# A change to a kernel

A Trainium2 kernel in raw Bass. Each change is traced through the code before it is run; then its result is given, and at the end why.

## The inputs

The reference program's inputs, by name, type and shape:

~~~text
x: float32 [1250, 768]
src: int32 [20000]
dst: int32 [20000]
L0_gnn_W1: float32 [1024, 768]
L0_gnn_att_src1: float32 [8, 128]
L0_gnn_att_dst1: float32 [8, 128]
L0_gnn_b1: float32 [1024]
L0_gnn_W2: float32 [768, 1024]
L0_gnn_att_src2: float32 [1, 768]
L0_gnn_att_dst2: float32 [1, 768]
L0_gnn_b2: float32 [768]
L0_mix_ln1_g: float32 [768]
L0_mix_ln1_b: float32 [768]
L0_mix_qkv_w: float32 [768, 2304]
L0_mix_qkv_b: float32 [2304]
L0_mix_w_orf: float32 [12, 64, 384]
L0_mix_proj_w: float32 [768, 768]
L0_mix_proj_b: float32 [768]
L0_mix_ln2_g: float32 [768]
L0_mix_ln2_b: float32 [768]
L0_mix_fc1_w: float32 [768, 3072]
L0_mix_fc1_b: float32 [3072]
L0_mix_fc2_w: float32 [3072, 768]
L0_mix_fc2_b: float32 [768]
L0_ffn_P: float32 [8, 768, 16]
L0_ffn_C: float32 [8, 64, 16]
L0_ffn_W1: float32 [8, 64, 16, 32]
L0_ffn_b1: float32 [8, 64, 32]
L0_ffn_W2: float32 [8, 64, 32, 16]
L0_ffn_b2: float32 [8, 64, 16]
L0_ffn_G1: float32 [128, 256]
L0_ffn_g1b: float32 [256]
L0_ffn_G2: float32 [256, 768]
L0_ffn_g2b: float32 [768]
L1_gnn_W1: float32 [768, 768]
L1_gnn_a_src1: float32 [8, 96]
L1_gnn_a_dst1: float32 [8, 96]
L1_gnn_b1: float32 [768]
L1_gnn_W2: float32 [768, 768]
L1_gnn_a_src2: float32 [1, 768]
L1_gnn_a_dst2: float32 [1, 768]
L1_gnn_b2: float32 [768]
L1_mix_W_qkv: float32 [768, 2304]
L1_mix_W_proj: float32 [768, 768]
L1_mix_b_proj: float32 [768]
L1_mix_gamma: float32 [768]
L1_mix_beta: float32 [768]
L1_mix_random_features: float32 [256, 64]
L1_ffn_w_in: float32 [512, 768]
L1_ffn_g_in: float32 [768]
L1_ffn_w_out: float32 [768, 256]
L1_ffn_g_out: float32 [256]
~~~

## The kernel

This version passes the check below. Parts that the changes do not touch are left out, as marked.

~~~python
from contextlib import ExitStack, contextmanager
import numpy as np
import concourse.bass as bass
from concourse import mybir
F32 = mybir.dt.float32
BF16 = mybir.dt.bfloat16
F32R = mybir.dt.float32r
F16 = mybir.dt.float16
I32 = mybir.dt.int32
I16 = mybir.dt.int16
ACT = mybir.ActivationFunctionType
ALU = mybir.AluOpType
# ... lines 13 to 15 left out
D = 768
NT = 10
TP = N // NT
KB = D // 128
HEADS = 12
HD = D // HEADS
HP = HEADS // 2
CHUNKS = [(0, 512), (512, 512), (1024, N - 1024)]
# ... lines 24 to 29 left out
ES, ER, EM, EH = 8, 16, 64, 32
EJ = EM * EH // 128
NPART = [(0, 0), (1, 0), (0, 1), (1, 1), (2, 0), (0, 2)]
LOGGED = (1, 3, 5, 7)
PLAIN = tuple(t for t in range(NT) if t not in LOGGED)
EXTRA = 128
RELEASED, RELEASED_AT = {}, []
def new_semaphore(nc, name):
    num = min(nc.free_semaphores, key=lambda n: (RELEASED.get(n, -1), n))
    return nc.alloc_semaphore(name, num=num)
class Stage:
    def __init__(self, nc, name):
        self.nc, self.name, self.sems = nc, name, []
# ... lines 43 to 45 left out
    def sb(self, name, shape, dt=F32):
        return self.ctx.enter_context(self.nc.sbuf_tensor(f"{self.name}_{name}", shape, dt))
    def ps(self, name, shape, dt=F32):
        return self.ctx.enter_context(self.nc.psum_tensor(f"{self.name}_{name}", shape, dt))
    def sem(self, name):
        s = new_semaphore(self.nc, f"{self.name}_{name}")
        self.sems.append(s)
        return s
# ... lines 54 to 60 left out
class Chain:
    def __init__(self, eng, sem, base=0):
        self.eng, self.sem, self.base, self.n = eng, sem, base, 0
    def done(self, ins):
        self.n += 1
        return ins.then_inc(self.sem, 1)
    def wait(self):
        self.eng.wait_ge(self.sem, self.base + self.n)
# ... lines 69 to 71 left out
def tokens(ap2d):
    return ap2d.rearrange("(t p) d -> p t d", p=TP)
def move_rows(eng, to, of, sem):
    eng.dma_start(to[0:ROWS], of[0:ROWS]).then_inc(sem, 16)
    eng.dma_start(to[ROWS:TP], of[ROWS:TP]).then_inc(sem, 16)
# ... lines 77 to 84 left out
    for _ in range(n):
        pe.matmul(bank[:, 0:256].rearrange("p (a n) -> p a n", a=2), ident[:], ident[:].unsqueeze(1).to_broadcast([128, 2, 128]),
                  start=True, stop=True)
class Edges:
    COLS, SLOTS = 8, 2
    def __init__(self, nc, sb, keys_d, adj_flat):
        self.nc, self.keys_d, self.adj_flat = nc, keys_d, adj_flat
        self.chunks = EC // self.COLS
        self.zero = sb("edge_zero", [TP, N // 2])
        self.key = sb("edge_key", [TP, EC])
        self.keys = sb("edge_keys", [TP, self.SLOTS, self.COLS * TP])
        self.weight = sb("edge_weight", [TP, TP], BF16)
        self.spare = sb("edge_spare", [TP, 1])
        self.off, self.val = sb("edge_off", [TP, EC], I32), sb("edge_val", [TP, EC])
        self.cleared = new_semaphore(nc, "edge_cleared")
        self.keys_ld = [new_semaphore(nc, f"edge_keys_ld{u}") for u in range(self.SLOTS)]
        self.cleared_n = 0
# ... lines 102 to 115 left out
    def __init__(self, nc, name, sb):
        self.room = sb(f"{name}_room", [128, NT * D])
        self.x = self.room[0:TP, :].rearrange("p (t d) -> p t d", t=NT)
        self.stored, self.stored_n = new_semaphore(nc, f"{name}_stored"), 32 * (NT // 2)
class EdgeCounts:
    def __init__(self, S, edges):
        self.edges, cols = edges, edges.COLS
        self.keys, self.keys_ld = edges.keys, edges.keys_ld
        self.total = S.sb("total", [TP, 2, cols])
        self.offset = S.sb("offset", [TP, 2, cols])
        self.summed, self.placed, self.ready = S.sem("edge_summed"), S.sem("edge_placed"), S.sem("edge_ready")
        self.added = [S.sem("added0"), S.sem("added1")]
        S.sems.append(edges.cleared)
        S.sems.extend(edges.keys_ld)
    def load(self, sp, k, u):
        sp.wait_ge(self.summed, (k - self.edges.SLOTS + 1) * self.edges.COLS)
        self.edges.load_keys(sp, k, u)
    def count(self, dve, k, u, nth):
        edges, cols = self.edges, self.edges.COLS
        own = bass.ds(k * cols, cols)
# ... lines 136 to 182 left out
        x_ld, gains_ld, low_ld, loaded = [S.sem(f"x_ld{g}") for g in range(pairs)], S.sem("gains_ld"), S.sem("low_ld"), S.sem("loaded")
# ... lines 184 to 333 left out
    def __init__(self, nc, name, sb, w_d):
        self.w, self.w_d = sb(f"{name}_w", [128, 2, KB, 128]), w_d
        self.loaded = new_semaphore(nc, f"{name}_first_ld")
    def load(self, sp):
        for k, c in enumerate((0, D)):
            sp.dma_start(self.w[:, k], kblocks(self.w_d)[:, :, c:c + 128]).then_inc(self.loaded, 16)
def performer_stage(nc, name, ident, y_parts, first, w_d, bias_cols, vbias_d, feat_d, per_head, m, scale, eps, out_d, edges=None, late=None, scan=None):
    mb_n = m // 128
    per = 512 // m
# ... lines 343 to 353 left out
    with Stage(nc, name) as S:
# ... lines 355 to 380 left out
        w_ld, w_high, w_split, o_st = S.sem("w_ld"), S.sem("w_high"), S.sem("w_split"), S.sem("o_st")
# ... lines 382 to 396 left out
        with nc.Block(no_gpsimd_drain=True) as block:
# ... lines 398 to 419 left out
                def store(g):
                    sp.wait_ge(o_kept, g * 4 + 5)
                    move_rows(sp, tokens(out_d)[:, :, bass.ds(g * 128, 128)], o[:], o_st)
# ... lines 423 to 465 left out
                def values(i, split):
                    g = i * 2
                    pe.wait_ge(w_split, split)
                    if not isinstance(i, int):
                        pe.wait_ge(exp_done, g * units + 1)
                    for t in range(NT):
                        if t >= 4 and t % 2 == 0:
                            pe.wait_ge(lo_done, g * 6 + 3 + t // 2 - 1)
                        for kb in range(KB):
                            for n, (yp, wp) in enumerate(passes):
                                ins = pe.matmul(wide[0:TP, phi_banks[t // 2], t % 2 * 256:t % 2 * 256 + 256],
                                                y_parts[yp][:, kb, t * TP:(t + 1) * TP], v_parts[wp][:, :, kb, :],
                                                start=(kb == 0 and n == 0), stop=(kb == KB - 1 and n == 2))
                        if t % 2 == 1:
                            ins.then_inc(v_proj, 1)
# ... lines 481 to 640 left out
            def _(dve):
# ... lines 642 to 658 left out
                def keep_values(i, first_bank=0, end=NT // 2):
                    for b in range(first_bank, end):
                        dve.wait_ge(v_proj, i * 5 + b + 1)
                        got = wide[0:TP, phi_banks[b], :].rearrange("p (t x c) -> p t x c", t=2, x=4)
                        to = v[:, 2 * b:2 * b + 2, :, 0:HD]
# ... lines 664 to 800 left out
class Shifts:
    def __init__(self, S, ident, heads, a_s, a_d, mx, a_s08, a_s02, shift_d, tps):
        self.ident, self.heads, self.shift_d, self.tps = ident, heads, shift_d, tps
        self.cols = a_s, a_d, mx, a_s08, a_s02
        self.m = S.sb("m", [TP, heads, NT])
        self.shift = S.sb("shift", [TP, 2, heads, NT])
        self.rows = S.sb("shift_rows", [heads * NT, 2, TP])
        self.chain, self.ready = S.sem("shift_chain"), S.sem("shift_ready")
        self.turned, self.kept, self.stored = S.sem("shift_turned"), S.sem("shift_kept"), S.sem("shift_stored")
    def make(self, dve):
        a_s, a_d, mx, a_s08, a_s02 = self.cols
        m, shift = self.m, self.shift
        steps_done = Chain(dve, self.chain)
        steps_done.done(dve.tensor_tensor(mx[:], mx[:], a_d[:], ALU.add))
        steps_done.done(dve.tensor_scalar(a_s02[:], a_s[:], 0.2, None, ALU.mult))
        steps_done.done(dve.tensor_scalar(a_s08[:], a_s[:], 0.8, None, ALU.mult))
        steps_done.wait()
        steps_done.done(dve.scalar_tensor_tensor(out=m[:], in0=mx[:], scalar=0.2, in1=mx[:], op0=ALU.mult, op1=ALU.max))
        steps_done.wait()
        dve.tensor_tensor(shift[:, 0], a_d[:], m[:], ALU.subtract).then_inc(self.ready, 1)
        dve.scalar_tensor_tensor(out=shift[:, 1], in0=a_d[:], scalar=0.2, in1=m[:],
                                 op0=ALU.mult, op1=ALU.subtract).then_inc(self.ready, 1)
# ... lines 823 to 827 left out
    def keep(self, dve):
        for r in range(2):
            dve.wait_ge(self.turned, r + 1)
            dve.tensor_copy(self.rows[:, r, :], self.tps(r)[0:self.heads * NT, 0:TP]).then_inc(self.kept, 1)
    def store(self, sp):
        sp.wait_ge(self.kept, 2)
        sp.dma_start(self.shift_d[:, 0:self.heads * N].rearrange("r (a n) -> a r n", n=TP), self.rows[:]).then_inc(self.stored, 16)
class FirstShift:
    def __init__(self, nc, name, sh, shift_d):
        self.sh, self.shift_d = sh, shift_d
        self.loaded = [new_semaphore(nc, f"{name}_first_sh_ld{u}") for u in range(2)]
    def load(self, sp):
# ... lines 840 to 849 stand in the diff
    first_of = {t0: p for p, (t0, _) in enumerate(pieces)}
    half = D // 2
    turns = [("a", 0)]
# ... lines 853 to 857 left out
    with Stage(nc, name) as S:
# ... lines 859 to 875 left out
        split, full_ready = S.sem("split"), S.sem("full_ready")
        xn_ld, x_ld = ([S.sem(f"{s}{p}") for p in range(len(pieces))] for s in ("xn_ld", "x_ld"))
        a_ld = [S.sem(f"a_ld{t}") for t in range(NT)]
        w_ld, bias_ld = [S.sem(f"w_ld{kb}") for kb in range(KB)], S.sem("bias_ld")
        centred = S.sem("centred")
        w_high, w_split, a_high, a_split = (S.sem(s) for s in ("w_high", "w_split", "a_high", "a_split"))
        rows_ld, chain = S.sem("rows_ld"), S.sem("chain")
# ... lines 883 to 889 stand in the diff
        shifts = Shifts(S, ident, *shift_of, lambda r: tps[:, r, KB * 128:KB * 128 + 128]) if shift_of is not None else None
        with nc.Block(no_gpsimd_drain=True) as block:
            @block.sync
            def _(sp):
                def load_tiles(to, src_d, sem, p):
                    tiles = slice(*pieces[p])
                    move_rows(sp, to[:, tiles, :], tokens(src_d)[:, tiles, :], sem[p])
                def load_a(t):
                    move_rows(sp, a[:, t, :], attn_d[t * TP:(t + 1) * TP, :], a_ld[t])
                def load_w(kb):
                    sp.dma_start(w[:, kb, :], w_d[kb * 128:(kb + 1) * 128, :]).then_inc(w_ld[kb], 16)
# ... lines 901 to 916 left out
                if shifts is not None:
                    shifts.store(sp)
                load_tiles(h, xn_d, xn_ld, 1)
                sp.wait_ge(w_split, KB)
                load_tiles(x, x_d, x_ld, 1)
                for t in range(5, NT):
                    load_a(t)
                load_tiles(h, xn_d, xn_ld, 2)
                load_tiles(x, x_d, x_ld, 2)
# ... lines 926 to 933 stand in the diff
                        move_rows(sp, tokens(sum_d)[:, t - 1:t + 1, :], late.tiles[:], late.stored)
# ... lines 935 to 942 stand in the diff
                    n = nth[kind, t]
                    if kind == "y":
                        pe.wait_ge(normed, t + 1)
# ... lines 946 to 959 left out
                for t in range(NT):
# ... lines 961 to 965 left out
                    for kb in range(KB):
                        if t == 0:
                            pe.wait_ge(w_split, kb + 1)
# ... lines 969 to 982 left out
            def _(act):
# ... lines 984 to 990 left out
                def keep_a(t):
# ... lines 992 to 995 left out
                    act.copy(aT_hi[:, t % 2], turned_a(t)).then_inc(a_high, 1)
                def high_w(kb):
                    act.wait_ge(w_ld[kb], 16)
# ... lines 999 to 1029 left out
            def _(dve):
# ... lines 1031 to 1063 left out
                def total(t):
# ... lines 1065 to 1068 left out
                    else:
# ... lines 1070 to 1073 left out
                        to = late.tiles[:, t - NT + 2, :] if late is not None and t >= NT - 2 else x[:, t, :]
# ... lines 1075 to 1103 left out
def fc1_stage(nc, ident, yT, w_d, bias_cols, hidden, mask_d, rows_d, mx, next_cols, next_d, counts_d, logs_d):
# ... lines 1105 to 1109 left out
    with Stage(nc, "fc1") as S:
# ... lines 1111 to 1115 left out
        w_ld = [S.sem("w_ld0"), S.sem("w_ld1")]
        bias_ld, w_high, w_split, done, kept = (S.sem(s) for s in ("bias_ld", "w_high", "w_split", "done", "kept"))
        scan = MaxScan(S, mask_d, rows_d, 8, mx, room)
        next_st = S.sem("next_st")
        counts, log, absent = S.sb("counts", [TP, N], I16), S.sb("log", [TP, N]), S.sb("absent", [TP, N])
        counts_ld, at_least_one, absent_set, logged, log_ready, log_st = (S.sem(s) for s in (
            "counts_ld", "at_least_one", "absent_set", "logged", "log_ready", "log_st"))
        with nc.Block(no_gpsimd_drain=True) as block:
            @block.sync
            def _(sp):
                sp.dma_start(bias[:], bias_cols).then_inc(bias_ld, 16)
                def load(g, u):
                    sp.dma_start(w[:, u], kblocks(w_d)[:, :, bass.ds(g * 128, 128)]).then_inc(w_ld[u], 16)
# ... lines 1129 to 1230 left out
class LateSums:
    SLOTS = 4
    def __init__(self, nc, acc):
        self.acc = acc
        self.stored = [new_semaphore(nc, f"late_sums_st{u}") for u in range(self.SLOTS)]
    def wait(self, sp):
        for u in range(self.SLOTS):
            sp.wait_ge(self.stored[u], 32 * len(range(u, NT, self.SLOTS)))
def fc2_stage(nc, hidden, w_d, bias_d, more_bias_d, sum_d, ahead, ident, shift_of, first, late, expert_parts):
    groups = [(0, 4), (4, 3), (7, 3)]
    kb_n = 4 * KB
    steps = [(g, k) for g in range(len(groups)) for k in range(kb_n)]
    WR, HL, AS = 4, 3, LateSums.SLOTS
    wide, half = 4 * TP, D // 2
    with Stage(nc, "fc2") as S:
# ... lines 1246 to 1251 left out
        w_ld = [S.sem(f"w_ld{u}") for u in range(WR)]
        acc_ld = [S.sem(f"acc_ld{u}") for u in range(AS)]
        bias_ld, bias_ready, based, ahead_ld = (S.sem(s) for s in ("bias_ld", "bias_ready", "based", "ahead_ld"))
        w_high, w_split, x_high, x_split, step_done, o_done, summed = (S.sem(s) for s in (
# ... lines 1256 to 1263 left out
        def wait_step(eng, i):
            g, k = steps[i]
            if k == kb_n - 1:
                eng.wait_ge(o_done, sum(groups[g]))
            else:
                eng.wait_ge(step_done, g * (kb_n - 1) + k + 1)
        with nc.Block(no_gpsimd_drain=True) as block:
            @block.sync
            def _(sp):
                def load_acc(t):
                    if t >= AS:
                        sp.wait_ge(stored[t % AS], 32 * (t // AS))
                    move_rows(sp, acc[:, t % AS, :], sum_d[t * TP:(t + 1) * TP, :], acc_ld[t % AS])
                def store(t):
                    sp.wait_ge(summed, t + 1)
                    move_rows(sp, sum_d[t * TP:(t + 1) * TP, :], acc[:, t % AS, :], stored[t % AS])
                for i, (g, k) in enumerate(steps):
                    if i >= WR:
# ... lines 1282 to 1290 stand in the diff
                        move_rows(sp, more[:], row_bcast(more_bias_d, TP), bias_ld)
                    if i == kb_n + WR:
                        sp.wait_ge(x_split, kb_n)
                    if i >= kb_n + WR and i % 4 == 0 and i // 4 - KB - 1 < len(ahead):
                        move_rows(sp, *ahead[i // 4 - KB - 1], ahead_ld)
                    if i == 42:
                        shifts.store(sp)
# ... lines 1298 to 1300 left out
                    if k == 6 and g:
                        for t in range(sum(groups[g - 1]) - groups[g - 1][1], sum(groups[g - 1])):
                            store(t)
# ... lines 1304 to 1306 left out
                for t in range(groups[-1][0], NT):
                    store(t)
                sp.wait_ge(shifts.stored, 16)
                sp.wait_ge(ahead_ld, 32 * len(ahead))
# ... lines 1311 to 1317 stand in the diff
                for i, (g, k) in enumerate(steps):
                    t0, tn = groups[g]
                    u = i % HL
# ... lines 1321 to 1325 left out
                    pe.wait_ge(w_split, i + 1)
# ... lines 1327 to 1343 left out
            def _(act):
                for i, (g, k) in enumerate(steps):
# ... lines 1346 to 1349 left out
                    act.copy(x_hi[:, u, 0:tn * TP], rows_of(g, k)).then_inc(x_high, 1)
                    act.wait_ge(w_ld[i % WR], 16 * (i // WR + 1))
                    act.copy(w_hi[:, u, :], w[:, i % WR, :]).then_inc(w_high, 1)
# ... lines 1353 to 1389 left out
class Counts:
    SLOTS = 3
    def __init__(self, adj_d, mask_d, counts_d):
        self.adj_d, self.mask_d, self.counts_d = adj_d, mask_d, counts_d
def gat_project_stage(nc, name, ident, x_d, k, act_kind, bias_d, w_d, heads, width, asrc_d, adst_d, h, a_s, a_d, rows_d,
                      ahead=(), h_d=None, ternary=None, edges=None, first=None):
    kb_n = k // 128
# ... lines 1397 to 1399 left out
    hh = max(heads // 2, 1)
    with Stage(nc, name) as S:
# ... lines 1402 to 1414 left out
        ahead_ld, h_st = S.sem("ahead_ld"), S.sem("h_st")
        if h is None:
            h = S.sb("h", [TP, NT, heads, width + 1])
        w_ld, att_ld, bias_ld = [S.sem(f"w_ld{u}") for u in range(ws)], S.sem("att_ld"), S.sem("bias_ld")
        w_high, w_split, x_high = S.sem("w_high"), S.sem("w_split"), S.sem("x_high")
# ... lines 1420 to 1423 left out
        if edges is not None:
            slots = edges.SLOTS
            adj = S.sb("adj", [TP, slots, 2, N])
            mask = S.sb("mask", [TP, NT, N], BF16)
            counts = S.sb("counts", [TP, N], I16)
# ... lines 1429 to 1723 left out
class Ternary:
    def __init__(self, win_d, wout_d, rounded_d, wmean):
        self.weights = ((win_d, KB, 2 * wout_d.shape[0]), (wout_d, wout_d.shape[0] // 128, D))
        self.rounded_d, self.wmean = rounded_d, wmean
class BitRows:
    def __init__(self, sb, ternary, gin_d):
        self.weights, self.wmean, self.rounded_d = ternary.weights, ternary.wmean, ternary.rounded_d
        self.gin_d = gin_d
        self.quantised = [sb(f"w{k}q", [128, kb_n, cols], BF16) for k, (_, kb_n, cols) in enumerate(self.weights)]
        self.q = sb("q", [TP, NT, D], BF16)
        self.amax = sb("amax", [TP, NT])
class MaxScan:
    def __init__(self, S, mask, rows_d, heads, mx, room=None, slots=2, base=0):
        self.base = base
        self.rows_d, self.heads, self.mx, self.slots = rows_d, heads, mx, slots
        self.mask_d = None if len(mask.shape) == 3 else mask
        if room is not None:
            self.mask, self.row, self.sums = room
        else:
            self.mask = mask if self.mask_d is None else S.sb("mask", [TP, NT, N], BF16)
            self.row = S.sb("row", [TP, slots, N])
            self.sums = S.sb("sums", [TP, 2, N], BF16)
        self.top = S.sb("top", [TP, 2, NT])
        self.mask_ld, self.row_ld = S.sem("mask_ld"), [S.sem("row_ld0"), S.sem("row_ld1")]
        self.top_done, self.scanned, self.paced = S.sem("top_done"), S.sem("scanned"), S.sem("paced")
    def load(self, eng):
        for hd in range(self.heads):
            u = hd % self.slots
            if hd >= self.slots:
                eng.wait_ge(self.top_done, (hd - self.slots + 1) * NT)
            move_rows(eng, self.row[:, u, :], row_bcast(self.rows_d[hd * N:(hd + 1) * N], TP), self.row_ld[u])
            if hd == 0 and self.mask_d is not None:
                move_rows(eng, self.mask[:], tokens(self.mask_d), self.mask_ld)
# ... lines 1757 to 1761 left out
    def tiles(self, dve, hd, u, d0, d1):
        for d in range(d0, d1):
            dve.tensor_tensor_reduce(self.sums[:, d % 2, :], self.mask[:, d, :], self.row[:, u, :], 1.0, NEG,
# ... lines 1765 to 1767 left out
                dve.nop().then_inc(self.paced, 1)
    def finish(self, dve, hd, u):
        dve.tensor_copy(self.mx[:, bass.ds(hd, 1), :], self.top[:, u:u + 1, :]).then_inc(self.scanned, 1)
    def head(self, dve, hd, u, n):
# ... lines 1772 to 1778 stand in the diff
    PR, LEAD = NT // 2, 5
    np_, nl = len(PLAIN), len(LOGGED)
    order = [0, 2, 1, 4, 3, 6, 5, 8, 7, 9]
    pos = {s: k for k, s in enumerate(order)}
    with Stage(nc, name) as S:
        h = S.sb("h", [TP, NT, heads, w])
# ... lines 1785 to 1789 left out
        o = [S.sb("o", [TP, NT, per]), ahead.last]
        ops = S.ps("ops", [128, 2, 4, 512])
        sh_ld, o_st = first.loaded, [S.sem("o_st0"), S.sem("o_st1")]
        S.sems.extend(first.loaded)
        if late is not None:
# ... lines 1795 to 1800 stand in the diff
        def wait_weights(eng, hd, s):
            if s in LOGGED:
                eng.wait_ge(p_logged, hd * nl + nl + LOGGED.index(s) + 1)
            else:
                eng.wait_ge(p_done, hd * np_ + np_ + PLAIN.index(s) + 1)
        with nc.Block(no_gpsimd_drain=True) as block:
            @block.sync
            def _(sp):
                for u in range(2):
                    sp.nop().then_inc(o_st[u], 32)
                def load(hd, u):
                    for r in range(2):
# ... lines 1813 to 1835 stand in the diff
                    sp.wait_ge(late.stored, 32)
                for u in range(2):
                    sp.wait_ge(o_st[u], 32 * (heads // 2) + 32 - 32 * u)
            @block.gpsimd
            def _(pool):
                def mask(hd):
                    for n, s in enumerate(LOGGED):
                        pool.wait_ge(u_done, hd * NT + s + 1)
                        for r0, r1 in ((0, ROWS), (ROWS, TP)):
                            pool.dma_start(e[r0:r1, s, :], logs_d[n, r0:r1, :], accum_op=ALU.add).then_inc(masked[n], 16)
# ... lines 1846 to 1848 left out
            def _(act):
                def keep_out(hd, u, t):
                    b = t // 3
                    if t == 0:
                        act.wait_ge(rden_ready, hd + 1)
                        act.wait_ge(o_st[u], (hd - u) * 16 + 32)
                    act.activation(o[u][:, t, :], ops[0:TP, u, b, t % 3 * w:t % 3 * w + per], ACT.Copy,
                                   scale=rden[:, t:t + 1]).then_inc(o_kept, 1)
                def body(hd, last=None):
                    for k, s in enumerate(order):
                        if s in LOGGED:
                            act.wait_ge(masked[LOGGED.index(s)], hd * 32 + 32)
                            act.wait_ge(p_used, hd * NT + pos[s] + PR + 1)
                            act.activation(p[:, pos[s] % PR, :], e[:, s, :], ACT.Exp,
                                           bias=a_s02[:, bass.ds(hd, 1), s]).then_inc(p_logged, 1)
                        else:
                            act.wait_ge(u_done, hd * NT + s + 1)
                            act.activation(e[:, s, :], e[:, s, :], ACT.Exp,
                                           bias=a_s02[:, bass.ds(hd, 1), s]).then_inc(e_done, 1)
# ... lines 1868 to 1880 left out
            def _(dve):
# ... lines 1882 to 1904 left out
                def weights(hd, u, last=None, more=True):
                    for s in range(NT):
                        if s == 3 and last is not None:
                            scales(*last)
                        if isinstance(hd, int) and hd == 0:
                            for n in begin[s]:
                                ahead_of(hd, u, n, more)
                        else:
                            ahead_of(hd, u, s + LEAD, more)
# ... lines 1914 to 1919 stand in the diff
                with dve.Fori(0, heads // 2 - 1) as i:
                    for u in range(2):
                        weights(i * 2 + u + 1, 1 - u, (i * 2 + u, u))
                weights(heads - 1, 1, (heads - 2, 0), more=False)
                scales(heads - 1, 1)
            @block.tensor
            def _(pe):
# ... lines 1927 to 1941 left out
                pe.wait_ge(o_kept, heads * NT + NT)
                keep_warm(pe, ops[:, 0, 0, :], ident, 6)
class OneHeadIn:
    def __init__(self, nc, name, k, width, bias_d, w_d, asrc_d, adst_d):
        self.nc, self.name, self.kb_n, self.ctx, self.w_ctx = nc, name, k // 128, ExitStack(), ExitStack()
        self.last, self.stored_n = self.sb(self.ctx, "last", [TP, NT, width]), k - width
        self.bias, self.att = self.sb(self.ctx, "bias", [TP, k]), self.sb(self.ctx, "att", [TP, 2, D])
        self.w = self.sb(self.w_ctx, "w", [128, self.kb_n, D])
        self.from_d = bias_d, w_d, asrc_d, adst_d
        self.w_ld, self.rows_ld = new_semaphore(nc, f"{name}_w_ld"), new_semaphore(nc, f"{name}_rows_ld")
    def sb(self, ctx, s, shape, dt=F32):
        return ctx.enter_context(self.nc.sbuf_tensor(f"{self.name}_{s}", shape, dt, side="right"))
# ... lines 1954 to 1963 stand in the diff
class FirstCounts:
    def __init__(self, nc, name, tiles, counts_d):
        self.tiles, self.counts_d, self.loaded = tiles, counts_d, new_semaphore(nc, f"{name}_first_counts_ld")
    def load(self, sp):
        move_rows(sp, self.tiles[:], tokens(self.counts_d)[:, 0:2, :], self.loaded)
def one_head_project_stage(nc, name, ident, x_d, k, act_kind, own, mask_d, first, h_hi, h_lo, a_s08, a_s02, sh):
    kb_n = k // 128
# ... lines 1971 to 1973 left out
    with Stage(nc, name) as S:
        w, w_hi, w_lo = own.w, S.sb("w_hi", [128, kb_n, D], F32R), own.low_parts(S.ctx)
        bias, att = own.bias, own.att
        S.sems += [own.w_ld, own.rows_ld]
# ... lines 1978 to 1996 left out
        w_high, w_split, x_high = S.sem("w_high"), S.sem("w_split"), S.sem("x_high")
# ... lines 1998 to 2221 left out
def one_head_attend_stage(nc, name, ident, counts_d, first, h_hi, h_lo, a_s08, a_s02, sh, base_d, x, mv, eps=None, xT=None, bit=None, more=None):
# ... lines 2223 to 2229 left out
    with Stage(nc, name) as S:
        later = S.sb("counts", [TP, NT - 2, N], I16)
# ... lines 2232 to 2244 left out
            shift, ascale = S.sb("shift", [TP, NT]), S.sb("ascale", [TP, NT])
# ... lines 2246 to 2273 left out
        with nc.Block(no_gpsimd_drain=True) as block:
# ... lines 2275 to 2399 left out
            def _(dve):
# ... lines 2401 to 2463 left out
                for i in range(END if bit is not None else count + 2):
# ... lines 2465 to 2470 left out
                    if 0 <= i - 1 < count:
# ... lines 2472 to 2474 left out
                        if j < NT and s % 2 == 0:
                            dve.wait_ge(counts_ld[s // 2] if s >= 2 else first.loaded, 32)
                        dve.scalar_tensor_tensor(out=e[:, j % US, 0:wd], in0=e[:, j % US, 0:wd], scalar=1.0,
                                                 in1=first.tiles[:, s, cols] if s < 2 else later[:, s - 2, cols], op0=ALU.min, op1=ALU.mult).then_inc(p_done, 1)
                    if 0 <= i - 2 < count:
# ... lines 2480 to 2482 left out
                        dve.tensor_tensor(lo[:, j % PR, 0:wd], e[:, j % US, 0:wd], hi[:, j % PR, 0:wd].bitcast(F32),
                                          ALU.subtract).then_inc(lo_done, 1)
# ... lines 2485 to 2509 left out
class RouterIn:
    def __init__(self, nc, p_d):
        self.p_d, self.loaded = p_d, new_semaphore(nc, "router_p_ld")
    def place(self, sb):
        self.pw = sb("router_pw", [128, KB, 128])
    def load(self, sp):
        sp.dma_start(self.pw[:], kblocks(self.p_d)).then_inc(self.loaded, 16)
class ExpertParts:
    def __init__(self, w1_d, parts_d):
        self.w1_d, self.parts_d = w1_d, parts_d
    def place(self, S):
        self.w1, self.pieces = S.sb("e_w1", [128, EM * EH]), S.sb("e_w1p", [128, 3, EM * EH], BF16)
# ... lines 2522 to 2541 stand in the diff
        self.z, self.w1 = sb("z", [128, 2, N], BF16), sb("w1", [128, 2, EM * EH], BF16)
        self.w2, self.b2 = sb("w2", [128, 2, EJ + 1, ER]), sb("b2", [EM, 2, 32])
        self.b1 = sb("b1", [128, ES, EJ])
        self.from_d = z_parts_d, w1_parts_d, b1_d, w2_d, b2_d
    def load_parts(self, sp, s, u, sem):
        z_parts_d, w1_parts_d, _, _, _ = self.from_d
        rows = slice(s * ER, (s + 1) * ER)
# ... lines 2549 to 2551 left out
    def load_bias(self, sp, sem):
        of = self.from_d[2].rearrange("s (m hh j) -> hh m s j", hh=2, j=EJ)
        for hh in range(2):
            sp.dma_start(self.b1[hh * EM:(hh + 1) * EM], of[hh]).then_inc(sem, 16)
    def load_second(self, sp, s, u, sem):
        w2_d, b2_d = self.from_d[3:]
        of = w2_d[s].rearrange("(mi hh jt) j r -> hh mi j jt r", mi=4, hh=2)
        for hh in range(2):
            for mi in range(4):
                sp.dma_start(self.w2[hh * EM + mi:(hh + 1) * EM:4, u, 0:EJ, :], of[hh, mi]).then_inc(sem, 16)
        sp.dma_start(self.b2[:, u, 0:ER], b2_d[s]).then_inc(sem, 16)
def router_stage(nc, ident, xT, ahead, c_d, z_parts_d, wT, doubled, g2_cols, g2_d, first):
    sm = ES * EM
    with Stage(nc, "router") as S:
        pw = ahead.pw
        S.sems.append(ahead.loaded)
        cb = S.sb("cb", [128, sm])
        zT, zr = S.sb("zT", [128, N]), S.sb("zr", [128, N])
        zp = S.sb("zp", [128, 3, N], BF16)
        raw, less, e = (S.sb(s, [TP, 2, ES, EM]) for s in ("raw", "less", "e"))
# ... lines 2572 to 2576 left out
        zps = S.ps("zps", [128, 3, 512])
        wps = S.ps("wps", [128, 2, 512])
        c_ld = S.sem("c_ld")
        z_done, z_kept, s_done, s_kept = (S.sem(s) for s in ("z_done", "z_kept", "s_done", "s_kept"))
# ... lines 2581 to 2587 stand in the diff
            return ((t + 1) * TP - 1) // 512
        with nc.Block(no_gpsimd_drain=True) as block:
            @block.sync
            def _(sp):
# ... lines 2592 to 2600 left out
                sp.wait_ge(z_split, 3)
                sp.dma_start(z_parts_d.rearrange("k p n -> p k n"), zp[:]).then_inc(parts_st, 16)
# ... lines 2603 to 2605 left out
                for t0, t1 in ((0, 4), (4, 8), (8, NT)):
                    cols = slice(t0 * TP, t1 * TP)
                    sp.wait_ge(w_kept, 2 * t1)
                    for two in range(2):
                        here, there = slice(two * EM, (two + 1) * EM), slice((1 - two) * EM, (2 - two) * EM)
                        sp.dma_start(wT[there, two:ES:2, cols], wT[here, two:ES:2, cols]).then_inc(doubled, 16)
                sp.wait_ge(g2_st, 16)
                sp.wait_ge(parts_ld, 16 * 2 * 2 * len(NPART))
# ... lines 2614 to 2627 stand in the diff
                    c0, cn = CHUNKS[c]
                    for kb in range(KB):
                        ins = pe.matmul(zps[:, c, 0:cn], pw[:, kb, :], xT[:, kb, c0:c0 + cn],
                                        start=(kb == 0), stop=(kb == KB - 1))
                    ins.then_inc(z_done, 1)
                def scores(t):
                    pe.wait_ge(z_kept, chunk_of(t) + 1)
                    if t >= 2:
                        pe.wait_ge(s_kept, t - 1)
                    pe.matmul(sps[0:TP, t % 2, :], zT[:, t * TP:(t + 1) * TP], cb[:], start=True, stop=True).then_inc(s_done, 1)
                pe.wait_ge(ahead.loaded, 16)
# ... lines 2639 to 2657 left out
            def _(act):
                def keep_scores(t):
# ... lines 2660 to 2663 left out
                    act.copy(raw[:, t % 2].rearrange("p s m -> p (s m)"), sps[0:TP, t % 2, :]).then_inc(s_kept, 1)
# ... lines 2665 to 2668 left out
                def keep_weights(t):
                    cols = slice(t * TP, (t + 1) * TP)
                    got = wps[:, t % 2, :].rearrange("p (b n) -> p b n", b=4)[:, :, 0:TP]
                    act.wait_ge(turned, t + 1)
                    for two in range(2):
                        here = slice(two * EM, (two + 1) * EM)
                        act.copy(wT[here, two:ES:2, cols], got[here]).then_inc(w_kept, 1)
                def keep_latent(c):
# ... lines 2677 to 2682 stand in the diff
                exps(0)
                keep_latent(1)
                keep_latent(2)
                for t in range(NT):
                    if t and t + 1 < NT:
                        keep_scores(t + 1)
                    if t:
# ... lines 2690 to 2695 stand in the diff
                dve.memset(cb[:], 0.0).then_inc(cb_zero, 1)
                dve.memset(first.b2[:, :, ER:32], 0.0).then_inc(cleared, 1)
                dve.memset(first.w2[:, :, EJ, :], 0.0).then_inc(cleared, 1)
                def best_of(t):
# ... lines 2700 to 2704 left out
                def take(t):
# ... lines 2706 to 2710 left out
                    dve.tensor_tensor(e[:, u], raw[:, u], best, ALU.subtract).then_inc(diff, 1)
# ... lines 2712 to 2745 left out
def expert_stage(nc, first, wT, doubled, combT, comb_stored, g2_d, x, mix_weights):
# ... lines 2747 to 2751 left out
    with Stage(nc, "expert") as S:
# ... lines 2753 to 2762 left out
        with nc.Block(no_gpsimd_drain=True) as block:
# ... lines 2764 to 2784 left out
            def _(pe):
# ... lines 2786 to 2795 left out
                def sums(q):
# ... lines 2797 to 2840 left out
class MixWeights:
    def __init__(self, nc, w1_d, b1_cols, w2_d):
        self.from_d = w1_d, b1_cols, w2_d
        self.loaded = new_semaphore(nc, "mix_w_ld")
    def place(self, sb):
        self.w1, self.b1, self.w2 = sb("mix_w1", [128, 2, 128]), sb("mix_b1", [128, 2]), sb("mix_w2", [128, 2, D])
    def load(self, sp):
        w1_d, b1_cols, w2_d = self.from_d
        sp.dma_start(self.b1[:], b1_cols).then_inc(self.loaded, 16)
        sp.dma_start(self.w1[:], w1_d.rearrange("p (g n) -> p g n", g=2)).then_inc(self.loaded, 16)
        sp.dma_start(self.w2[:], kblocks(w2_d)).then_inc(self.loaded, 16)
# ... lines 2852 to 2876 left out
        def piece(q):
            return tps[:, q % 2, 0:KB // 2 * 128].rearrange("p (kb n) -> p kb n", kb=KB // 2)[:, :, 0:TP]
# ... lines 2879 to 2998 left out
        loaded = S.sem("loaded")
# ... lines 3000 to 3182 left out
def gat_one_head(nc, name, ident, x_d, k, act_kind, own, counts_d, mask_d, base_d, x_of, mv_of,
                 eps=None, xT_of=None, bit_of=None, more=None):
    with ExitStack() as ctx:
        h_hi, h_lo = (ctx.enter_context(nc.sbuf_tensor(f"{name}_{s}", [TP, NT, D + 2], F32R)) for s in ("h_hi", "h_lo"))
        sh = ctx.enter_context(nc.sbuf_tensor(f"{name}_sh", [TP, 2, N], F32))
        a_s08, a_s02 = (ctx.enter_context(nc.sbuf_tensor(f"{name}_{s}", [TP, NT], F32)) for s in ("a_s08", "a_s02"))
        first = FirstCounts(nc, name, ctx.enter_context(nc.sbuf_tensor(f"{name}_counts01", [TP, 2, N], I16)), counts_d)
# ... lines 3190 to 3198 left out
def gps_two_layers(nc, inp, out_d):
# ... lines 3200 to 3203 left out
    xn_d, attn_d, sum_d, x2_d = (dram(s, [N, D]) for s in ("xn_d", "attn_d", "sum_d", "x2_d"))
    counts_d = dram("counts_d", [N, N], I16)
    h0_d, h1_d = dram("h0_d", [N, 8 * 129]), dram("h1_d", [N, 8 * 97])
# ... lines 3207 to 3210 left out
    logs_d = dram("logs_d", [len(LOGGED), TP, N])
    g1a_d, g1b_d = dram("g1a_d", [N, 7 * 128]), dram("g1b_d", [N, 7 * 96])
    rows_d, shift_d = dram("rows_d", [8 * N]), dram("shift_d", [2, 8 * N])
# ... lines 3214 to 3217 left out
    def sb(ctx, name, shape, dt=F32, side="left"):
        return ctx.enter_context(nc.sbuf_tensor(name, shape, dt, side=side))
    def high_low(ctx, name, side="left"):
        return sb(ctx, f"{name}_hi", [128, KB, N], F32R, side), sb(ctx, f"{name}_lo", [128, KB, N], F32R, side)
    with ExitStack() as top:
        ident = sb(top, "ident", [128, 128])
# ... lines 3224 to 3226 left out
        with ExitStack() as ctx:
            edges = Edges(nc, lambda s, shape, dt=F32: sb(ctx, s, shape, dt), keys_d, adj_flat)
            late = LateRows(nc, "xn", lambda s, shape: sb(ctx, s, shape))
# ... lines 3230 to 3239 left out
        with ExitStack() as graph:
            with ExitStack() as mlp:
# ... lines 3242 to 3249 left out
                first_shift = FirstShift(nc, "gat00att", rows[:, 0:4 * N].rearrange("p (u r n) -> p u r n", u=2, r=2), shift_d)
                counts = rows[:, 4 * N:4 * N + NT * N // 2].bitcast(I16).rearrange("p (t n) -> p t n", t=NT)
                a_s08, a_s02 = (rows[:, c0:c0 + 8 * NT].rearrange("p (h t) -> p h t", h=8) for c0 in (9 * N, 9 * N + 8 * NT))
                sums = LateSums(nc, sb(mlp, "late_sums", [TP, LateSums.SLOTS, D], side="right"))
# ... lines 3254 to 3257 left out
            own = OneHeadIn(nc, "gat01proj", 1024, 128, inp["L0_gnn_b1"], inp["L0_gnn_W2"],
                            inp["L0_gnn_att_src2"], inp["L0_gnn_att_dst2"])
            gat_attend_stage(nc, "gat00att", ident, counts, 8, 128, a_s08, a_s02, shift_d, g1a_d, h0_d, own, logs_d, first_shift, sums=sums)
        with ExitStack() as layer:
            with ExitStack() as ffn:
# ... lines 3263 to 3269 left out
                with ExitStack() as ctx:
# ... lines 3271 to 3277 left out
                    doubled = new_semaphore(nc, "router_doubled")
                    router_stage(nc, ident, xT, router_in, inp["L0_ffn_C"], z_parts_d, wT, doubled, inp["L0_ffn_g2b"], g2_d, first)
                    combT, comb_stored = xT[:, 0, :], new_semaphore(nc, "comb_stored")
                    expert_stage(nc, first, wT, doubled, combT, comb_stored, g2_d, x1, mix_weights)
                parts = high_low(layer, "y1")
                mix_stage(nc, ident, combT, comb_stored, mix_weights, x1, 1e-5, x2_d, xn_d, parts)
            first = FirstWeights(nc, "perf1", lambda s, shape: sb(layer, s, shape), inp["L1_mix_W_qkv"])
            gat_project_stage(nc, "gat10proj", ident, xn_d, D, None, None, inp["L1_gnn_W1"], 8, 96,
                              inp["L1_gnn_a_src1"], inp["L1_gnn_a_dst1"], None, a_s, a_d, rows_d, h_d=h1_d, ternary=ternary, first=first)
            performer_stage(nc, "perf1", ident, parts, first, inp["L1_mix_W_qkv"], None, None, inp["L1_mix_random_features"], False, 256,
                            1.0, 1e-6, attn_d, scan=(mask_d, rows_d, 8, mx))
# ... lines 3289 to 3302 stand in the diff
                                      lambda: sb(ctx, "mv3", [TP, NT, 2], side="right"),
                                      bit_of=lambda: BitRows(lambda s, shape, dt=F32: sb(ctx, f"bitrows_{s}", shape, dt, side="right"),
                                                             ternary, inp["L1_ffn_g_in"]))
            bitlinear_stage(nc, ident, x3, bit, inp["L1_ffn_g_out"], out_d)
# ... lines 3307 to 3349 left out
~~~

## The check

Each version is built for the chip and then run in the instruction-level simulator with its race detector on. The run must end, and the outputs must be finite and agree with the reference within bounds. A version can fail by a data race, a semaphore race, a deadlock, NaN or inf, wrong values, a read of memory that it has not written, or a refusal by the build. The simulator fills memory that was never written with NaN and refuses most reads of bytes that still belong to an earlier tile.

## Change 1, to the kernel above

~~~diff
--- before.py
+++ after.py
@@ -840,10 +840,17 @@
         for u in range(2):
             for r in range(2):
                 move_rows(sp, self.sh[:, u, r, :], row_bcast(self.shift_d[r, u * N:(u + 1) * N], TP), self.loaded[u])
+class PlainCounts:
+    def __init__(self, nc, name, tiles, counts_d):
+        self.tiles, self.counts_d = tiles, counts_d
+        self.loaded = {s: new_semaphore(nc, f"{name}_counts_ld{s}") for s in PLAIN}
+    def load(self, sp):
+        for s in PLAIN:
+            move_rows(sp, self.tiles[:, s, :], tokens(self.counts_d)[:, s, :], self.loaded[s])
 class LateStore:
     def __init__(self, nc, name, tiles):
         self.tiles, self.stored = tiles, new_semaphore(nc, f"{name}_late_st")
-def proj_stage(nc, name, ident, attn_d, w_d, bias_d, xn_d, x_d, sum_d, eps, gain, shift, yT, ahead=(), more_shift_d=None,
+def proj_stage(nc, name, ident, attn_d, w_d, bias_d, xn_d, x_d, sum_d, eps, gain, shift, yT, counts=None, more_shift_d=None,
                shift_of=None, first=None, late=None):
     turn = yT is not None
     pieces = [(0, 2), (2, 5), (5, NT)]
@@ -883,7 +890,6 @@
         turned, kept, y_kept, h_done, h_read, var_ready, std_ready = (S.sem(s) for s in (
             "turned", "kept", "y_kept", "h_done", "h_read", "var_ready", "std_ready"))
         normed, sum_ready, stored = S.sem("normed"), S.sem("sum_ready"), S.sem("stored")
-        ahead_ld = S.sem("ahead_ld")
         def turned_a(t):
             n = nth["a", t]
             return tps[:, n % 2, 0:KB * 128].rearrange("p (kb n) -> p kb n", kb=KB)[:, :, 0:TP]
@@ -926,8 +932,8 @@
                 if first is not None:
                     sp.wait_ge(shifts.stored, 16)
                     first.load(sp)
-                for to, src_d in ahead:
-                    move_rows(sp, to, src_d, ahead_ld)
+                if counts is not None:
+                    counts.load(sp)
                 for t in range(1, NT, 2):
                     sp.wait_ge(sum_ready, t + 1)
                     if late is not None and t == NT - 1:
@@ -935,8 +941,6 @@
                     else:
                         move_rows(sp, tokens(sum_d)[:, t - 1:t + 1, :], x[:, t - 1:t + 1, :], stored)
                 sp.wait_ge(stored, 32 * NT // 2 - (32 if late is not None else 0))
-                if ahead:
-                    sp.wait_ge(ahead_ld, 32 * len(ahead))
             @block.tensor
             def _(pe):
                 def turn_tile(kind, t):
@@ -1282,9 +1286,9 @@
                         sp.wait_ge(w_split, i - WR + 1)
                     sp.dma_start(w[:, i % WR, :], w_d[k * 128:(k + 1) * 128, :]).then_inc(w_ld[i % WR], 16)
                     t0, tn = groups[g]
-                    if i == 20:
+                    if i == 4:
                         expert_parts.load(sp)
-                    if i == 50:
+                    if i == 56:
                         expert_parts.store(sp)
                     if i == 10:
                         move_rows(sp, bias[:], row_bcast(bias_d, TP), bias_ld)
@@ -1311,7 +1315,7 @@
                 sp.wait_ge(expert_parts.stored, 16)
             @block.gpsimd
             def _(pool):
-                expert_parts.make(pool)
+                expert_parts.make(pool, lambda eng, n: eng.wait_ge(w_split, 6 + 2 * n))
             @block.tensor
             def _(pe):
                 keep_warm(pe, ops[:, 3, :], ident, 9)
@@ -1772,7 +1776,7 @@
         self.start(dve, hd, u, n)
         self.tiles(dve, hd, u, 0, NT)
         self.finish(dve, hd, u)
-def gat_attend_stage(nc, name, ident, adj, heads, width, a_s08, a_s02, shift_d, out_d, h_d, ahead, logs_d, first, late=None, sums=None):
+def gat_attend_stage(nc, name, ident, adj, heads, width, a_s08, a_s02, shift_d, out_d, h_d, ahead, logs_d, first, late=None, sums=None, counts=None):
     per = width
     w = per + 1
     banks = [(0, 3), (3, 3), (6, 3), (9, 1)]
@@ -1795,6 +1799,8 @@
             S.sems.append(late.stored)
         if sums is not None:
             S.sems.extend(sums.stored)
+        if counts is not None:
+            S.sems.extend(counts.loaded.values())
         u_done, e_done, p_done, p_used = (S.sem(s) for s in ("u_done", "e_done", "p_done", "p_used"))
         chain, rden_ready, o_kept = (S.sem(s) for s in ("chain", "rden_ready", "o_kept"))
         p_logged, masked = S.sem("p_logged"), [S.sem(f"masked{n}") for n in range(nl)]
@@ -1813,23 +1819,22 @@
                         move_rows(sp, sh[:, u, r, :], row_bcast(shift_d[r, bass.ds(hd * N, N)], TP), sh_ld[u])
                 def store(hd, u):
                     sp.wait_ge(o_kept, hd * NT + 3 * NT)
-                    move_rows(sp, tokens(out_d)[:, :, bass.ds(hd * per, per)], o[u][:], o_st[u])
+                    move_rows(sp, tokens(out_d)[:, :, hd * per:(hd + 1) * per], o[u][:], o_st[u])
                 for t in range(NT):
                     move_rows(sp, h[:, t].rearrange("p h w -> p (h w)"), h_d[t * TP:(t + 1) * TP, :], h_ld[t])
                 if sums is not None:
                     sums.wait(sp)
-                ahead.load(sp)
-                def next_rows(hd, u):
+                def next_rows(hd):
                     sp.wait_ge(u_done, (hd - 1) * NT)
-                    load(hd, u)
-                next_rows(2, 0)
-                next_rows(3, 1)
+                    load(hd, hd % 2)
+                next_rows(2)
+                next_rows(3)
                 store(0, 0)
-                with sp.Fori(1, heads // 2 - 1) as i:
-                    next_rows(i * 2 + 2, 0)
-                    store(i * 2 - 1, 1)
-                    next_rows(i * 2 + 3, 1)
-                    store(i * 2, 0)
+                for hd in range(4, heads):
+                    next_rows(hd)
+                    ahead.load_weights(sp, (2 * hd - 8, 2 * hd - 7))
+                    store(hd - 3, (hd - 3) % 2)
+                ahead.load_rows(sp)
                 store(heads - 3, 1)
                 store(heads - 2, 0)
                 if late is not None:
@@ -1914,6 +1919,8 @@
                         if s not in LOGGED:
                             dve.wait_ge(e_done, hd * np_ + PLAIN.index(s) + 1)
                             dve.wait_ge(p_used, hd * NT + pos[s] + PR + 1)
+                            if counts is not None and isinstance(hd, int) and hd == 0:
+                                dve.wait_ge(counts.loaded[s], 32)
                             dve.scalar_tensor_tensor(out=p[:, pos[s] % PR, :], in0=e[:, s, :], scalar=1.0, in1=adj[:, s, :],
                                                      op0=ALU.min, op1=ALU.mult).then_inc(p_done, 1)
                 weights(0, 0)
@@ -1954,10 +1961,12 @@
     def low_parts(self, ctx):
         self.w_ctx.close()
         return self.sb(ctx, "w_lo", [128, self.kb_n, D], F32R)
-    def load(self, sp):
-        bias_d, w_d, asrc_d, adst_d = self.from_d
-        for kb in range(self.kb_n):
-            sp.dma_start(self.w[:, kb, :], w_d[kb * 128:(kb + 1) * 128, :]).then_inc(self.w_ld, 16)
+    def load_weights(self, sp, blocks):
+        for kb in blocks:
+            if kb < self.kb_n:
+                sp.dma_start(self.w[:, kb, :], self.from_d[1][kb * 128:(kb + 1) * 128, :]).then_inc(self.w_ld, 16)
+    def load_rows(self, sp):
+        bias_d, _, asrc_d, adst_d = self.from_d
         move_rows(sp, self.bias[:], row_bcast(bias_d, TP), self.rows_ld)
         move_rows(sp, self.att[:, 0, :], row_bcast(asrc_d, TP), self.rows_ld)
         move_rows(sp, self.att[:, 1, :], row_bcast(adst_d, TP), self.rows_ld)
@@ -2522,20 +2531,28 @@
         self.w1_ld, self.split, self.less, self.stored = (S.sem(s) for s in ("e_w1_ld", "e_w1_split", "e_w1_less", "e_w1_st"))
     def load(self, sp):
         sp.dma_start(self.w1[:], self.w1_d.rearrange("s r n -> (s r) n")).then_inc(self.w1_ld, 16)
-    def make(self, pool):
+    PIECES = 4
+    def make(self, pool, pace):
         tiles = self.w1[:].rearrange("p (m hh j) -> p j hh m", hh=2, j=EJ)
-        def piece(k):
-            return self.pieces[:, k, :].rearrange("p (j hh m) -> p j hh m", hh=2, j=EJ)
+        step, done = EJ // self.PIECES, 0
         pool.wait_ge(self.w1_ld, 16)
         for k in range(3):
-            if k:
-                pool.wait_ge(self.less, k)
-            pool.tensor_copy(piece(k), tiles).then_inc(self.split, 1)
-            if k < 2:
-                pool.wait_ge(self.split, k + 1)
-                pool.tensor_tensor(tiles, tiles, piece(k), ALU.subtract).then_inc(self.less, 1)
+            to = self.pieces[:, k, :].rearrange("p (j hh m) -> p j hh m", hh=2, j=EJ)
+            for n in range(self.PIECES):
+                js = slice(n * step, (n + 1) * step)
+                pace(pool, done)
+                done += 1
+                if k:
+                    pool.wait_ge(self.less, (k - 1) * self.PIECES + n + 1)
+                pool.tensor_copy(to[:, js], tiles[:, js]).then_inc(self.split, 1)
+            for n in range(self.PIECES if k < 2 else 0):
+                js = slice(n * step, (n + 1) * step)
+                pace(pool, done)
+                done += 1
+                pool.wait_ge(self.split, k * self.PIECES + n + 1)
+                pool.tensor_tensor(tiles[:, js], tiles[:, js], to[:, js], ALU.subtract).then_inc(self.less, 1)
     def store(self, sp):
-        sp.wait_ge(self.split, 3)
+        sp.wait_ge(self.split, 3 * self.PIECES)
         sp.dma_start(self.parts_d.rearrange("k p n -> p k n"), self.pieces[:]).then_inc(self.stored, 16)
 class ExpertIn:
     def __init__(self, sb, z_parts_d, w1_parts_d, b1_d, w2_d, b2_d):
@@ -2581,7 +2598,7 @@
         best_ready, taken, diff, exp_done, chosen, summed, scaled, weighed = (S.sem(s) for s in (
             "best_ready", "taken", "diff", "exp_done", "chosen", "summed", "scaled", "weighed"))
         turned, w_kept = S.sem("turned"), S.sem("w_kept")
-        z_split, pchain = S.sem("z_split"), S.sem("pchain")
+        z_split, z_less = S.sem("z_split"), S.sem("z_less")
         parts_st, g2_st, parts_ld, w_ld = (S.sem(s) for s in ("parts_st", "g2_st", "parts_ld", "w_ld"))
         cb_zero, cleared = S.sem("cb_zero"), S.sem("cleared")
         def chunk_of(t):
@@ -2614,14 +2631,10 @@
                 sp.wait_ge(w_ld, 16 * (2 + 2 * 9))
             @block.gpsimd
             def _(pool):
-                steps_done = Chain(pool, pchain)
                 pool.wait_ge(z_kept, 3)
-                for k in range(3):
-                    nc.gpsimd.tensor_copy(zp[:, k, :], zT[:] if k == 0 else zr[:]).then_inc(z_split, 1)
+                for k in range(2):
                     pool.wait_ge(z_split, k + 1)
-                    if k < 2:
-                        steps_done.done(nc.gpsimd.tensor_tensor(zr[:], zT[:] if k == 0 else zr[:], zp[:, k, :], ALU.subtract))
-                        steps_done.wait()
+                    nc.gpsimd.tensor_tensor(zr[:], zT[:] if k == 0 else zr[:], zp[:, k, :], ALU.subtract).then_inc(z_less, 1)
             @block.tensor
             def _(pe):
                 def latent(c):
@@ -2677,6 +2690,10 @@
                     c0, cn = CHUNKS[c]
                     act.wait_ge(z_done, c + 1)
                     act.copy(zT[:, c0:c0 + cn], zps[:, c, 0:cn]).then_inc(z_kept, 1)
+                def split_latent(k):
+                    if k:
+                        act.wait_ge(z_less, k)
+                    act.copy(zp[:, k, :], zT[:] if k == 0 else zr[:]).then_inc(z_split, 1)
                 keep_latent(0)
                 keep_scores(0)
                 keep_scores(1)
@@ -2690,6 +2707,8 @@
                         exps(t)
                     if t:
                         keep_weights(t - 1)
+                    if t in (1, 3, 5):
+                        split_latent(t // 2)
                 keep_weights(NT - 1)
             @block.vector
             def _(dve):
@@ -3289,14 +3308,15 @@
         with ExitStack() as graph:
             counts = sb(graph, "counts1", [TP, NT, N], I16)
             a_s08, a_s02 = (sb(graph, f"{s}_1", [TP, 8, NT]) for s in ("a_s08", "a_s02"))
+            plain_counts = PlainCounts(nc, "gat10att", counts, counts_d)
             late = LateStore(nc, "proj1", sb(graph, "late1", [TP, 2, D]))
             first_shift = FirstShift(nc, "gat10att", sb(graph, "sh1", [TP, 2, 2, N]), shift_d)
             proj_stage(nc, "proj1", ident, attn_d, inp["L1_mix_W_proj"], inp["L1_mix_b_proj"], xn_d, x2_d, sum_d,
-                       1e-5, inp["L1_mix_gamma"], inp["L1_mix_beta"], None, ahead=[(counts[:], tokens(counts_d))], more_shift_d=inp["L1_gnn_b2"],
+                       1e-5, inp["L1_mix_gamma"], inp["L1_mix_beta"], None, counts=plain_counts, more_shift_d=inp["L1_gnn_b2"],
                        shift_of=(8, a_s, a_d, mx, a_s08, a_s02, shift_d), first=first_shift, late=late)
             own = OneHeadIn(nc, "gat11proj", D, 96, inp["L1_gnn_b1"], inp["L1_gnn_W2"],
                             inp["L1_gnn_a_src2"], inp["L1_gnn_a_dst2"])
-            gat_attend_stage(nc, "gat10att", ident, counts, 8, 96, a_s08, a_s02, shift_d, g1b_d, h1_d, own, logs_d, first_shift, late)
+            gat_attend_stage(nc, "gat10att", ident, counts, 8, 96, a_s08, a_s02, shift_d, g1b_d, h1_d, own, logs_d, first_shift, late, counts=plain_counts)
         with ExitStack() as ctx:
             x3, _, bit = gat_one_head(nc, "gat11", ident, g1b_d, D, "elu", own, counts_d, mask_d, sum_d,
                                       lambda: sb(ctx, "x3", [TP, NT, D], side="right"),
~~~

### Trace

1. The diff in order:
   - `PlainCounts`: six semaphores, one per s in `PLAIN`, and loads of `tiles[:, s, :]`.
   - `proj_stage`: `ahead`, `ahead_ld` and its closing wait go; `counts.load(sp)` comes in.
   - fc2: the expert load moves from i == 20 to 4, the store from 50 to 56, and `make` gets a pace on `w_split`.
   - `gat_attend_stage`: the counts semaphores join `S.sems`; the SP loop is unrolled; `ahead.load` becomes `load_weights` and `load_rows`; DVE gains a counts wait at head 0.
   - `ExpertParts.make`: four pieces per pass, with `split` reaching 12 and `less` reaching 8.
   - Router: the three `zp` copies move from Pool to ACT, and `pchain` becomes `z_less`.
   - Layer 1 calls: pass `plain_counts`.

2. Are all the counts that attend reads loaded? `LOGGED = (1, 3, 5, 7)`, so `PLAIN` is 0, 2, 4, 6, 8, 9. The printed read `in1=adj[:, s, :]` sits under `if s not in LOGGED`. Each `move_rows` adds 16 + 16 = 32 on its own semaphore, and DVE waits for 32 before reading s = 0, 2, ..., 9. The call `weights(0, 0)` passes the int 0, so `isinstance(hd, int) and hd == 0` holds there. Later heads follow on the same DVE stream after those waits. The shapes are [TP, N] on both sides, both I16, so no cast is made. That read is ordered.

3. Does removing `ahead_ld` let a stage clear something in flight? The new semaphores are made outside `proj_stage` and are listed in the attend stage's `S.sems`. DVE has waited for all six full counts before that stage ends. The tile `counts1` lives in `graph`, which spans both stages. Nothing else printed writes it between. This closes.

4. SP loop in attend, heads = 8. The old loop ran i = 1, 2: rows 4, store 1, rows 5, store 2, rows 6, store 3, rows 7, store 4. The new loop, hd = 4: rows 4, weight blocks (0, 1), `store(1, 1)`. At hd = 5: rows 5, blocks (2, 3), `store(2, 0)`. At hd = 7: rows 7, blocks (6, 7), `store(4, 0)`. Then stores 5 and 6 follow as before. For k = 1024, `kb_n` is 8 and all blocks 0..7 load. For k = 768, `kb_n` is 6 and `if kb < self.kb_n` drops 6 and 7. `w_ld` keeps its totals of 128 and 96, and `rows_ld` keeps its moves. In layer 0 `sums.wait(sp)` still stands before all of them. The final `o_st` waits keep the same store counts. No fault is found here.

5. fc2 timing: there are 3 groups × 24 = 72 steps. At i = 4 SP has waited for `w_split` 1, then issues the `e_w1` load. Pool waits `w1_ld` 16, then paces at 6, 8, ..., with done = 0..19, so the last is 6 + 38 = 44. At i = 56 SP has waited for `w_split` 53 and then waits `split` 12. Of the weight loads, reaching `w_split` 44 needs only 0..43, already issued, so no cycle forms. The wait is by value on a count that PE also reads as `i + 1`.

6. Pieces: EJ = 64·32/128 = 16, so step = 4. For k = 0, copies n = 0..3 give `split` 1..4; sub n waits `split` n + 1 and gives `less` 1..4. For k = 1, copy n waits `less` n + 1, giving `split` 5..8; its sub n waits 5 + n. For k = 2, copy n waits `less` 5 + n, and `split` ends at 12. Does sub 0 overlap copy 1, which may still run? Sub 0 writes j 0..3, bytes 0..15 of every 64, while copy 1 reads bytes 16..31. They interleave but share no byte. All operands are in SBUF with at most three free dims, as before, so Pool may take them.

7. Router, Pool side: sub 0 runs after `z_kept` 3 and `z_split` 1, and writes `zr`. ACT copy 1 waits `z_less` 1. Sub 1 waits `z_split` 2, which itself follows `z_less` 1, so the in-place read of `zr` is ordered. ACT copy 2 waits `z_less` 2. SP stores `zp` after `z_split` 3. `t in (1, 3, 5)` gives k = 0, 1, 2. PE needs neither `z_split` nor `z_less` in printed lines, so no cycle shows.

8. Router, ACT side, k = 0: `split_latent(0)` has no wait, because `if k` is false. It reads all of `zT[:]`. Who wrote it? ACT itself, in `act.copy(zT[:, c0:c0 + cn], ...).then_inc(z_kept, 1)` for c = 0, 1, 2. The old reader, Pool, stood behind `pool.wait_ge(z_kept, 3)`. Does another wait between `keep_latent(2)` and t = 1 stand in for it?
   - `keep_scores(2)` depends on `scores(2)`, which waits `z_kept` for `chunk_of(2) + 1`. With TP at most 128, (3·128 − 1)//512 = 0, so it asks only for 1.
   - A score tile touching chunk 2 needs (t + 1)·TP > 1024, so t is at least 8, later than t = 1.
   - `keep_weights(0)` waits `turned` 1, which belongs to tile 0. Lines 2639 to 2657 on PE are left out, but no printed wait for `z_kept` 3 feeds ACT.

   So the copies of chunks 1 and 2 have no semaphore edge to this read.

9. Does program order on ACT suffice? The Trainium skill (VectorE: DVE Perf Modes) says a same-engine read-after-write is not made safe by the drain, and reports a stale read on ScalarE for an accumulator output used as the next scale. It also says that one intervening DVE op removes it on the chip. Here several ACT instructions intervene, so values would likely be right. A race detector counting only semaphore edges would still report the pair. The kernel's own style points that way: `steps_done.wait()` on DVE in `Shifts.make` guards same-engine reads. The skill does not say how far program order orders ACT.

10. Weighing: counts, weight blocks, pacing and pieces close by their numbers. Values should stay right, since the three-way split is the same arithmetic. The one open place is ACT reading `zT` behind its own writes with no wait on `z_kept`. That is present on every schedule, and if the detector demands an edge, it is met as a data race in the router. The forecast is a data race, held with moderate confidence.

Verdict before the run: it fails with a data race (chance of passing: 42 in 100).

### Result

The version failed with a data race.

~~~text
RaceCondition: Single-core race (core 0)
READ(router_zT) without proper synchronization with prior op WRITE(router_zT) which is Activation instruction #1193, but this READ is only synchronized with Activation instructions through #1192.
Prior Instruction I-15145 : ACT TensorCopy wait:S[router_z_done]>=2 out=[dt.float32@router_zT_set+512:[[1250, 128], [1, 512]]] in=[dt.float32@router_zps_set+512:[[1536, 128], [1, 512]]]  update:S[router_z_kept]++1
Current Instruction I-15158 : ACT TensorCopy out=[dt.bfloat16@router_zp_set:[[3750, 128], [1, 1250]]] in=[dt.float32@router_zT_set:[[1250, 128], [1, 1250]]]  update:S[router_z_split]++1
~~~

## Trying a fix

Step 8 found this fault: the read in I-15158 is `split_latent(0)`, and I-15145, which waits for `router_z_done` 2, is `keep_latent(1)`. The repair can supply a wait for all three `z_kept` increments, placed just before that read.

~~~diff
--- before.py
+++ after.py
@@ -2694,4 +2694,6 @@
                     if k:
                         act.wait_ge(z_less, k)
+                    else:
+                        act.wait_ge(z_kept, 3)
                     act.copy(zp[:, k, :], zT[:] if k == 0 else zr[:]).then_inc(z_split, 1)
                 keep_latent(0)
~~~

The wait for `z_kept` 3 covers the three ACT copies into `zT`, all issued before t = 1, so it adds no cycle. Copies 1 and 2 read `zr` behind `z_less`, and Pool rewrites `zr` only after `z_split` 2. No count or space total changes. The remaining risk is a second fault that the first one hid, in the later layer 1 stages or in left-out lines; the printed counts there close, so a pass is likely. Chance of passing: 87 in 100.

The patched version passed the check.

The run confirms that a wait for `z_kept` 3 ahead of the first `zp` copy clears the reported race, and that no second fault was hidden behind it; the patched version was not run on a chip. The patch cures the fault: ACT now reads `zT` only once its own three writes are complete. It gives up only ACT's freedom to start that copy earlier. The rest of the change stands, and no other printed place needs the same mend.

## Why change 1 failed

The rule that decides the case comes from the message: program order on ACT does not count as completion, so an engine that reads its own output needs a wait or an explicit drain that covers the completion of each write it reads, for example a wait on that write's semaphore or on one that another engine raises after waiting for it. The first chunk of `zT` had such a stand-in: PE waits for `z_kept` 1 before the score matmuls whose results ACT then copies. Before the change the reader was Pool, behind `pool.wait_ge(z_kept, 3)`; that line stayed with Pool when the copy moved.

The Trainium skill's page on the Vector engine reports stale same-engine reads between consecutive DVE ops, and one ScalarE case, and says that one intervening DVE op removes the DVE hazard. Here other ACT instructions intervene, so harm on a chip is unclear.

The trace in hindsight. The forecast was right, and by the real cause. Step 8 decided it, and its counts hold with TP = 125: (3·125 − 1)//512 = 0, and tile 8 is the first to touch chunk 2. Step 8 rested partly on PE lines left out; the message confirms that they supply no edge to chunk 1. Step 9 left open whether the detector accepts ACT program order; the result settles that it does not, even with other ACT instructions between. The patched version keeps the rest of the change, so the counts, weight blocks and pieces closed in steps 2 to 7 pass in the simulator as a whole, though no run tested them one by one.

To carry over. When a reader moves from another engine to the engine that wrote the data, check that the old engine's wait on the writer's semaphore moves with it, or that another wait already stands in for it, for every chunk the read covers; same-engine program order did not satisfy the detector here.
